# A change to a kernel

A Trainium2 kernel in raw Bass. Each change is traced through the code before it is run; then its result is given, and at the end why.

## The reference

~~~python
import numpy as np
import jax
import jax.numpy as jnp
def _softmax(x, axis=-1):
    return jax.nn.softmax(x, axis=axis)
def _gelu(x):
    return jax.nn.gelu(x, approximate=True)
def _silu(x):
    return jax.nn.silu(x)
def _sigmoid(x):
    return jax.nn.sigmoid(x)
def _layernorm(x, axis=-1, eps=1e-05):
    m = jnp.mean(x, axis=axis, keepdims=True)
    v = jnp.var(x, axis=axis, keepdims=True)
    return (x - m) / jnp.sqrt(v + eps)
def _scatter_add(tgt, idx, src, axis=0):
    return tgt.at[idx].add(src)
def _segment_sum(src, seg, n):
    return jax.ops.segment_sum(src, seg, n)
kernel_name = 'mk_recurrent_d1_jaxref_r4_da2846'
def setup_inputs(seed: int=0):
    np.random.seed(seed)
    _w = jnp.asarray
    def _L0_attn_setup():
        import jax, jax.numpy as jnp
        import numpy as np
        D_IN = 512
        D_OUT = 512
        NUM_HEADS = 16
        HEAD_DIM = D_OUT // NUM_HEADS
        BLOCK_SIZE = 512
        BATCH = 4
        key = jax.random.key(seed)
        k_x, k_q, k_k, k_v, k_o = jax.random.split(key, 5)
        scale = 1.0 / np.sqrt(D_IN)
        return {'x': jax.random.normal(k_x, (BATCH, BLOCK_SIZE, D_IN), dtype=jnp.float32), 'Wq': jax.random.normal(k_q, (D_OUT, D_IN), dtype=jnp.float32) * scale, 'Wk': jax.random.normal(k_k, (D_OUT, D_IN), dtype=jnp.float32) * scale, 'Wv': jax.random.normal(k_v, (D_OUT, D_IN), dtype=jnp.float32) * scale, 'Wo': jax.random.normal(k_o, (D_OUT, D_OUT), dtype=jnp.float32) * scale}
    _L0_attn_in = _L0_attn_setup()
    def _L0_ffn_setup():
        import jax, jax.numpy as jnp
        import numpy as np
        B, S, D, H = (4, 512, 512, 2048)
        def fwht(x):
            orig_shape = x.shape
            n = orig_shape[-1]
            x = x.reshape(-1, n)
            h = 1
            while h < n:
                xb = x.reshape(-1, n // (2 * h), 2, h)
                a = xb[:, :, 0, :]
                b = xb[:, :, 1, :]
                x = jnp.stack([a + b, a - b], axis=2).reshape(-1, n)
                h *= 2
            scale = jnp.asarray(1.0 / np.sqrt(n), dtype=x.dtype)
            return (x * scale).reshape(orig_shape)
        key = jax.random.key(seed)
        kx, k1, k2, k3 = jax.random.split(key, 4)
        x = jax.random.normal(kx, (B, S, D), dtype=jnp.float32)
        W1 = jax.random.normal(k1, (H, D), dtype=jnp.float32) * (1.0 / np.sqrt(D))
        W2 = jax.random.normal(k2, (D, H), dtype=jnp.float32) * (1.0 / np.sqrt(H))
        W3 = jax.random.normal(k3, (H, D), dtype=jnp.float32) * (1.0 / np.sqrt(D))
        return {'x': x, 'W1': W1, 'W2': W2, 'W3': W3}
    _L0_ffn_in = _L0_ffn_setup()
    _d = {'L0_attn_x': _L0_attn_in['x'], 'L0_attn_Wq': _L0_attn_in['Wq'], 'L0_attn_Wk': _L0_attn_in['Wk'], 'L0_attn_Wv': _L0_attn_in['Wv'], 'L0_attn_Wo': _L0_attn_in['Wo'], 'L0_ffn_W1': _L0_ffn_in['W1'], 'L0_ffn_W2': _L0_ffn_in['W2'], 'L0_ffn_W3': _L0_ffn_in['W3']}
    _x0 = _d['L0_attn_x']
    _d['L0_attn_x'] = jax.random.normal(jax.random.fold_in(jax.random.key(seed), 1), (2, 1024, 512), dtype=_x0.dtype)
    del _x0
    return _d
def reference(L0_attn_x, L0_attn_Wq, L0_attn_Wk, L0_attn_Wv, L0_attn_Wo, L0_ffn_W1, L0_ffn_W2, L0_ffn_W3):
    def _L0_attn_ref(x, Wq, Wk, Wv, Wo):
        import jax, jax.numpy as jnp
        import numpy as np
        D_IN = 512
        D_OUT = 512
        NUM_HEADS = 16
        HEAD_DIM = D_OUT // NUM_HEADS
        BLOCK_SIZE = 512
        BATCH = 4
        b, t, _ = x.shape
        def proj(W):
            return (x @ W.T).reshape(b, t, NUM_HEADS, HEAD_DIM).transpose(0, 2, 1, 3)
        q, k, v = (proj(Wq), proj(Wk), proj(Wv))
        scores = jnp.einsum('bhqd,bhkd->bhqk', q, k) / jnp.sqrt(jnp.float32(HEAD_DIM))
        causal = jnp.triu(jnp.ones((t, t), dtype=bool), k=1)
        scores = jnp.where(causal, -jnp.inf, scores)
        attn = jax.nn.softmax(scores, axis=-1)
        ctx = jnp.einsum('bhqk,bhkd->bhqd', attn, v)
        ctx = ctx.transpose(0, 2, 1, 3).reshape(b, t, D_OUT)
        return ctx @ Wo.T
    def _L0_ffn_ref(x, W1, W2, W3):
        import jax, jax.numpy as jnp
        import numpy as np
        B, S, D, H = (4, 512, 512, 2048)
        def fwht(x):
            orig_shape = x.shape
            n = orig_shape[-1]
            x = x.reshape(-1, n)
            h = 1
            while h < n:
                xb = x.reshape(-1, n // (2 * h), 2, h)
                a = xb[:, :, 0, :]
                b = xb[:, :, 1, :]
                x = jnp.stack([a + b, a - b], axis=2).reshape(-1, n)
                h *= 2
            scale = jnp.asarray(1.0 / np.sqrt(n), dtype=x.dtype)
            return (x * scale).reshape(orig_shape)
        up_gate = jnp.einsum('bsd,hd->bsh', x, W1)
        up_lin = jnp.einsum('bsd,hd->bsh', x, W3)
        hidden = jax.nn.silu(up_gate) * up_lin
        hidden = fwht(hidden)
        out = jnp.einsum('bsh,dh->bsd', hidden, W2)
        return out
    x = L0_attn_x
    xn = _layernorm(x, axis=-1)
    s = _L0_attn_ref(xn, L0_attn_Wq, L0_attn_Wk, L0_attn_Wv, L0_attn_Wo)
    g = _silu(_L0_ffn_ref(xn, L0_ffn_W1, L0_ffn_W2, L0_ffn_W3))
    x = x + s * g
    return x
_drawn_inputs = setup_inputs
def setup_inputs(seed=0):
    import zlib
    import numpy as np
    out = dict(_drawn_inputs(seed))
    spreads = {}
    factors = {}
    for name, (base, spread) in spreads.items():
        noise = np.random.default_rng([zlib.crc32(name.encode()), seed]).standard_normal(out[name].shape)
        drawn = base * np.exp(spread * noise) if base else spread * noise
        out[name] = jnp.asarray(drawn.astype(out[name].dtype))
    for name, factor in factors.items():
        out[name] = (out[name] * factor).astype(out[name].dtype)
    return out
~~~

## The kernel

This version passes the check below. Parts that the changes do not touch are left out, as marked.

~~~python
import concourse.bass as bass
from concourse import mybir
from contextlib import ExitStack
import itertools
F32 = mybir.dt.float32
F32R = mybir.dt.float32r
F16 = mybir.dt.float16
BF16 = mybir.dt.bfloat16
ALU = mybir.AluOpType
ACT = mybir.ActivationFunctionType
AX = mybir.AxisListType
P = 128
B, S, D = 2, 1024, 512
HID = 2048
NH, DH = 16, 32
KT = D // P
JT = HID // P
NT = S // P
W = 512
NC = S // W
TPC = W // P
SCALE = float(DH) ** -0.5
# ... lines 23 to 28 stand in the diff
W2_SQUARES = {10: ((0, 0), (0, 1)), 11: ((0, 2), (0, 3))}
W2_SQUARES_OF_V = {5: ((1, 0), (1, 1)), 6: ((1, 2), (1, 3))}
# ... lines 31 to 35 left out
STACK = 3 * DH
# ... lines 37 to 39 left out
NS = len(STEPS)
NP = NS // 2
MAX_ORDER = [7, 0, 5, 1, 6, 2, 4, 3]
NE = 2
SLOTS = NH * NS
DRAIN = 6
CT_AT = 0
FFN_PRE = 8
# ... lines 48 to 55 left out
CTX_AT = [7, 10, 15]
# ... lines 57 to 65 left out
NB = 4
GROUPS = 4
LAST_SLAB_AT = 4
GMM = 3 * KT
FFN_SHARE = [4, 5, 4, 3, 5, 3, 4, 4, 4, 3, 5, 4]
X_PARTS = [(0, 1), (1, 2), (2, 3), (3, 4), (4, 6), (6, 8)]
# ... lines 72 to 74 left out
SCAN_AFTER = {10: (1,), 13: (2, 3)}
SQUARES_AFTER = {8: (0,), 13: (1,)}
# ... lines 77 to 82 stand in the diff
FFN_ALL = NH * GROUPS * GMM
def ffn_upto(g):
    even, last = SLOTS - NS, SLOTS + 2
    if g < even:
        return FFN_PRE + (g + 1) // NS * GROUPS * GMM + sum(FFN_SHARE[:(g + 1) % NS])
    done = FFN_PRE + even * GROUPS * GMM // NS
# ... lines 89 to 96 stand in the diff
    with ctx:
        def sb(name, shape, dt, stack=ctx):
            return stack.enter_context(nc.sbuf_tensor(name, shape, dt))
        def bank(name, banks=1):
            return ctx.enter_context(nc.psum_tensor(name, [P, banks, W], F32))
        def sem(name):
            return ctx.enter_context(nc.semaphore(name))
# ... lines 104 to 116 left out
        stats = sb("stats", [P, NT, 6], F32)
        mv = sb("mv", [P, NT, 2], F32)
# ... lines 119 to 124 stand in the diff
            hidden = sb("hidden", [P, JT, S], F32, r)
        w_hi = [sb(f"w{m}_hi", [P, KT, D], F32R) for m in range(2)]
        w_lo = [sb(f"w{m}_lo", [P, KT, D], F32R) for m in range(2)]
        wv_abs_r = sb("wv_abs_r", [P, KT, D], F32R)
        wv_hi = sb("wv_hi", [P, KT, D], F16)
        wv_lo = sb("wv_lo", [P, KT, D], F16)
        wht_in = [sb(f"wht_in{i}", [P, JT, P], F32) for i in range(2)]
# ... lines 132 to 138 stand in the diff
            widths = [min(W, (c + 1) * W - k * P) for c, k in STEPS]
            with ExitStack() as q:
                xt_hi = sb("xt_hi", [P, KT, S], F32R, q)
                xt_lo = sb("xt_lo", [P, KT, S], F32R, q)
            p_hi = [sb(f"p_hi{u}", [P, widths[2 * u] + widths[2 * u + 1]], F16, r) for u in range(NP)]
            p_lo = [sb(f"p_lo{u}", [P, widths[2 * u] + widths[2 * u + 1]], F16, r) for u in range(NP)]
            squares = sb("squares", [P, 2 * D], F16, r)
            expd = [sb(f"expd{i}", [P, 2 * W], F32, r) for i in range(NE)]
            sb("room_after_p", [P, 4 * KT * S - 2 * sum(widths) - 2 * D - 4 * NE * W], F16, r)
# ... lines 148 to 157 stand in the diff
            x16_hi = sb("x16_hi", [P, KT, S], F16, r)
# ... lines 159 to 166 stand in the diff
            scan = sb("scan", [P, 2, D], F32, r)
# ... lines 168 to 174 stand in the diff
        sb("room_after_g_hi0", [P, JT // 2, D], F16)
        g_lo = [sb("g_lo0", [P, JT // 2, D], F16)]
        sb("room_after_g_lo0", [P, JT // 2, D], F16)
        ct_hi = [sb(f"ct_hi{i}", [P, KT, P], F32R) for i in range(2)]
        ct_lo = [sb(f"ct_lo{i}", [P, KT, P], F32R) for i in range(2)]
# ... lines 180 to 186 stand in the diff
        h_lo = [sb(f"h_lo{i}", [P, JT // 2, P], F16) for i in range(2)]
        x_in = [sb(f"x_in{i}", [P, D], F32) for i in range(2)]
        y = [sb(f"y{i}", [P, D], F32) for i in range(2)]
        F = [bank("f0"), bank("f1")]
        S_PAIR = bank("s", 2)
        SB = [S_PAIR[:, i:i + 1, :] for i in range(2)]
        M = bank("m", 2)
        X = bank("xs")
        O = bank("o")
        const_ready = sem("const_ready")
        had_in = sem("had_in")
        phase_done = sem("phase_done")
        x_loaded = [sem(f"x_loaded{i}") for i in range(len(X_PARTS))]
        weight_in = [sem(f"weight_in{i}") for i in range(5)]
        w2_in = [sem(f"w2_in{i}") for i in range(5)]
        split_hi, split_lo = sem("split_hi"), sem("split_lo")
        stats_done, mv_done, var_done, sqrt_done, newton = (
            sem(n) for n in ("stats_done", "mv_done", "var_done", "sqrt_done", "newton"))
# ... lines 205 to 210 stand in the diff
        wo_in, wo_hi_done, wo_lo_done = sem("wo_in"), sem("wo_hi_done"), sem("wo_lo_done")
        qk_stored = [sem(f"qk_stored{i}") for i in range(NB)]
        wht_loaded = [sem(f"wht_loaded{i}") for i in range(2)]
        wht_step, wht_stored = sem("wht_step"), sem("wht_stored")
        ones_ready, ssq_ready = sem("ones_ready"), sem("ssq_ready")
        stack_in = [sem(f"stack_in{i}") for i in range(3)]
        max_ps, max_done, mt_ps, m_hi_done, m_lo_done, m_in = (
            sem(n) for n in ("max_ps", "max_done", "mt_ps", "m_hi_done", "m_lo_done", "m_in"))
        scores_ps, exp_done, mask_done, p_hi_done, p_lo_done, pv_done = (
            sem(n) for n in ("scores_ps", "exp_done", "mask_done", "p_hi_done", "p_lo_done", "pv_done"))
        max_begun, mask_begun = sem("max_begun"), sem("mask_begun")
        o_copied, rden_done, sum_done, ctx_done = (
            sem(n) for n in ("o_copied", "rden_done", "sum_done", "ctx_done"))
# ... lines 224 to 228 left out
        ct_ps, ct_hi_done, ct_lo_done, attn_ps, attn_done = (
            sem(n) for n in ("ct_ps", "ct_hi_done", "ct_lo_done", "attn_ps", "attn_done"))
        w2_sum, w2_sum_ps, g_scale_step = sem("w2_sum"), sem("w2_sum_ps"), sem("g_scale_step")
        had_ready, w2_hi_done, w2_lo_done = sem("had_ready"), sem("w2_hi_done"), sem("w2_lo_done")
        had_ps, g_hi_done, g_lo_done, g_stored = (
            sem(n) for n in ("had_ps", "g_hi_done", "g_lo_done", "g_stored"))
        g_in = [sem(f"g_in{i}") for i in range(2)]
        h_hi_done = [sem(f"h_hi_done{i}") for i in range(2)]
        h_lo_done = [sem(f"h_lo_done{i}") for i in range(2)]
        h_used = [sem(f"h_used{i}") for i in range(2)]
        silu_t, silu_s = sem("silu_t"), sem("silu_s")
        silu_a = [sem(f"silu_a{i}") for i in range(2)]
        x_again = [sem(f"x_again{i}") for i in range(2)]
# ... lines 242 to 248 stand in the diff
        def weights_loaded(b, i):
            return (b * len(range(i % 5, NQ, 5)) + i // 5 + 1) * 16
# ... lines 251 to 253 left out
        def after(e, s, count):
            if count > 0:
                e.wait_ge(s, count)
# ... lines 257 to 260 left out
        QK_GROUPS = ([(c, m, o) for c in range(NC - 1) for m in range(2) for o in range(KT)]
# ... lines 262 to 266 left out
        def group_bank(g):
            return (F[0], O if g < NQK else SB[0], X if g < NQK else O, F[1])[g % 4][:, 0, :]
# ... lines 269 to 286 left out
        def x16_no(b, t):
# ... lines 288 to 294 stand in the diff
                return M[:].rearrange("p b w -> p (b w)")[:, W - half:W + half], [(0, half), (half, 2 * half)]
            return X[:, 0, 0:(t + 1) * P], [(0, (t + 1) * P)]
        def masked_by_matmul(n, t):
            return 0 < n < NH and t not in MASK_ON_DVE
        def ct_bank(t):
# ... lines 300 to 305 stand in the diff
        def stacks_loaded(n):
            b, j = divmod(n, NH)
# ... lines 308 to 315 stand in the diff
        def masks_upto(n, u):
            return n * (NT // 2) + sum(masked_pair(i) for i in range(u + 1))
        def pair_widths(u):
            return widths[2 * u + 1], widths[2 * u]
# ... lines 320 to 322 left out
        def pair_bank(u):
            w1, w0 = pair_widths(u)
            return S_PAIR[:].rearrange("p b w -> p (b w)")[:, W - w1:W + w0]
# ... lines 326 to 335 left out
        for q in range(0, SLOTS, TPC):
            at = min(q // NS * NS + CTX_AT[q % NS // TPC], SLOTS + 2)
# ... lines 338 to 346 left out
        def _(sp):
            begin_at_one(sp, *y_stored)
# ... lines 349 to 354 stand in the diff
                xv = x[b].rearrange("(t p) d -> p t d", p=P)
                def load_part(i):
                    at = slice(*X_PARTS[i])
                    sp.dma_start(xb[:, at, :], xv[:, at, :]).then_inc(x_loaded[i], 16)
# ... lines 359 to 378 left out
            def project(b):
# ... lines 380 to 385 left out
                    load_slab(1)
# ... lines 387 to 394 stand in the diff
                    if b == 0:
# ... lines 396 to 399 left out
                    if g == FIRST_STACK:
                        for i in range(NB):
                            sp.wait_ge(qk_stored[i], (b * (NQK // NB) + (FIRST_HEAD_GROUP - i) // NB + 1) * QK_STORES)
# ... lines 403 to 407 left out
                for i in range(NB):
                    sp.wait_ge(qk_stored[i], (b + 1) * (NQK // NB) * QK_STORES)
                load_w13(b * NH + 1)
                store_maxima(b * NH)
            def scan_w13(t):
                if t > SCAN_FIRST:
# ... lines 414 to 419 stand in the diff
            def load_w13(n):
                after(sp, w13_lo_done, 4 * n)
# ... lines 422 to 433 stand in the diff
                    n = n0 + j
                    if j + 2 < NH:
                        after(sp, scores_ps, n * NP)
# ... lines 437 to 462 left out
            def tail(b):
                if b == 0:
                    for a in range(0, JT, 2):
# ... lines 466 to 469 left out
                        half, at = divmod(a, JT // 2)
# ... lines 471 to 512 left out
        def _(pool):
# ... lines 514 to 524 left out
            def slab_step(s, st, half, part):
# ... lines 526 to 547 left out
                if n > 1:
                    at = (slice(None), slice(part * n // 2, (part + 1) * n // 2))
                    o, a, c = dv[at][:, :, half, :], sv[at][:, :, 0, :], sv[at][:, :, 1, :]
                else:
                    at = slice(part * h * P // 2, (part + 1) * h * P // 2)
# ... lines 553 to 565 left out
            def w13_low(n, piece):
                pool.wait_ge(w13_hi_done, 2 * n + piece // 2 + 1)
                at = (slice(None), piece // 2, slice(piece % 2 * (D // 2), (piece % 2 + 1) * (D // 2)))
# ... lines 569 to 585 left out
            def heads(b):
                for j in range(NH):
# ... lines 588 to 601 left out
                    for part in range(2):
                        if n < LAST_SLAB_AT - 1:
                            late_steps(1)
                        of = j - LAST_SLAB_AT
# ... lines 606 to 608 left out
            for b in range(B):
                if b > 0:
                    pool.wait_ge(h_used[1], 1 + b * NT)
                pool.memset(vparts[:, :, :, 2 * DH:VN], 1.0).then_inc(ones_ready, 1)
                if b == 0:
# ... lines 614 to 619 stand in the diff
                for piece in range(4):
                    w13_low(b * NH, piece)
# ... lines 622 to 625 left out
        @block.scalar
        def _(act):
# ... lines 628 to 633 stand in the diff
            def root(b, half):
                c = slice(half * TPC, (half + 1) * TPC)
                act.wait_ge(var_done, 2 * b + half + 1)
                act.activation(std[:, c], var[:, c], ACT.Sqrt).then_inc(sqrt_done, 1)
            def xt(b, t):
# ... lines 639 to 641 left out
                act.activation(xt_hi[:, :, t * P:(t + 1) * P], xt_bank(t).rearrange("p (k c) -> p k c", k=KT),
                               ACT.Copy).then_inc(xt_hi_done, 1)
            def x16(b, t):
                act.wait_ge(xt_lo_done, b * NT + t + 1)
                act.activation(x16_hi[:, :, t * P:(t + 1) * P], xt_bank(t).rearrange("p (k c) -> p k c", k=KT),
                               ACT.Copy, scale=X_TOP).then_inc(x16_hi_done, 1)
            def project(b):
                def qk(g):
# ... lines 650 to 657 stand in the diff
                        split_weight(b, i)
# ... lines 659 to 669 stand in the diff
                        xt(b, t)
                    if g - 1 in WV_AT:
# ... lines 672 to 700 left out
            def scale_w13(n, m):
# ... lines 702 to 704 left out
                act.activation(w13[:, m, :], w13[:, m, :], ACT.Copy, scale=w13_scale[:, n % NH:n % NH + 1]
                               ).then_inc(w13_scaled, 1)
            def exp(q):
# ... lines 708 to 714 stand in the diff
                if masked_pair(u):
                    act.wait_ge(mask_done, masks_upto(n, u))
                after(act, pv_done, (n - 1) * NS + 2 * u + 2)
                act.activation(p_hi[u][:], expd[q % NE][:, 0:sum(pair_widths(u))], ACT.Copy
                               ).then_inc(p_hi_done, 1)
            def copy_o(n, c):
                act.wait_ge(pv_done, n * NS + (NS if c else TPC))
# ... lines 722 to 732 left out
            def w13_squares(n):
# ... lines 734 to 738 left out
                act.activation(scan_tile(n) if n else w13_hi[0][:], scan_tile(n), ACT.Square,
                               accum_out=w13_ssq[:, n:n + 1]).then_inc(w13_sum, 1)
            def w2_squares(slab, piece):
# ... lines 742 to 752 left out
                if slab < 2:
                    act.activation(SB[1][:, 0, :], v[:, piece * W:(piece + 1) * W], ACT.Square,
                                   accum_out=w2_ssq[:, column:column + 1]).then_inc(w2_sum, 1)
                else:
                    act.activation(squares[:], v[:, piece * 2 * D:(piece + 1) * 2 * D], ACT.Square,
                                   scale=1.0 if slab == 2 else 4.0,
                                   accum_out=w2_ssq[:, column:column + 1]).then_inc(w2_sum, 1)
            def w13_high(n, m):
                after(act, ffn_ps, (n - 1) * GROUPS)
                act.wait_ge(w13_scaled, 2 * n + m + 1)
                act.activation(w13_hi[n % 2][:, m, :], w13[:, m, :], ACT.Copy).then_inc(w13_hi_done, 1)
            def maxima_hi(n):
                act.wait_ge(mt_ps, n + 1)
                if n - 1 in SUM_PLAN:
                    act.wait_ge(w13_sum_ps, SUM_PLAN[n - 1] + 1)
# ... lines 768 to 774 stand in the diff
                act.wait_ge(split_lo, split_no(b, NQ))
                for i in range(NB):
                    act.wait_ge(qk_stored[i], (b + 1) * (NQK // NB) * QK_STORES)
# ... lines 778 to 809 left out
            def tail(b):
# ... lines 811 to 828 left out
                for t in range(NT):
                    if t >= 1:
                        attn_copy(t - 1)
                    if t < NT:
# ... lines 833 to 836 left out
                        if b == 0:
                            for a in (2 * t, 2 * t + 1):
                                act.wait_ge(had_ps, a + 1)
                                act.activation(g_hi[a // (JT // 2)][:, a % (JT // 2), :], had_bank(a), ACT.Copy,
                                               scale=g_scale[:, a:a + 1]).then_inc(g_hi_done, 1)
# ... lines 842 to 871 left out
        def _(dve):
            begin_at_one(dve, *silu_a)
            def split_weight(b, i):
                dve.wait_ge(split_hi, split_no(b, i) + 1)
                hi, lo = w_hi[i // KT], w_lo[i // KT]
# ... lines 877 to 897 left out
            def scale_wv(b, kt):
                dve.wait_ge(v_scale_step, 2)
                dve.wait_ge(wv_in, (b + 1) * 16)
                dve.tensor_tensor(wv_raw[:, kt, :], wv_raw[:, kt, :], v_scale[:], ALU.mult).then_inc(wv_scaled, 1)
            def split_wv(b, kt):
# ... lines 903 to 910 stand in the diff
                    dve.bn_stats(stats[:, t, :], xb[:, t, :]).then_inc(stats_done, 1)
            def normalise(b, half):
                tiles, c = range(half * TPC, (half + 1) * TPC), slice(half * TPC, (half + 1) * TPC)
# ... lines 914 to 917 left out
                dve.wait_ge(mv_done, (n + 1) * TPC)
                dve.tensor_scalar(var[:, c], mv[:, c, 1], EPS, None, ALU.add).then_inc(var_done, 1)
# ... lines 920 to 931 left out
            def xt(b, t):
                dve.wait_ge(xt_hi_done, b * NT + t + 1)
                at = (slice(None), slice(None), slice(t * P, (t + 1) * P))
                dve.tensor_tensor(xt_lo[at], xt_bank(t).rearrange("p (k c) -> p k c", k=KT),
                                  xt_hi[at].bitcast(F32), ALU.subtract).then_inc(xt_lo_done, 1)
            def x16(b, t):
                dve.wait_ge(x16_hi_done, x16_no(b, t))
                at = (slice(None), slice(None), slice(t * P, (t + 1) * P))
                dve.scalar_tensor_tensor(x16_lo[at], xt_bank(t).rearrange("p (k c) -> p k c", k=KT), X_TOP,
                                         x16_hi[at], ALU.mult, ALU.subtract).then_inc(x16_lo_done, 1)
            def scale_of_w13(n):
                at = (slice(None), tiles_of(n))
                power, scale = (v[at].bitcast(mybir.dt.int32) for v in (w13_pow, w13_scale))
# ... lines 945 to 957 left out
            def scale_of_g():
                power, scale = (v[:].bitcast(mybir.dt.int32) for v in (w2_power, w2_scale))
# ... lines 960 to 979 left out
                dve.tensor_scalar(g_scale[:], w13_unscale[:], h_top_back[:, 0:1], w2_scale[:, 0:1], ALU.mult, ALU.mult
                                  ).then_inc(g_scale_step, 1)
# ... lines 982 to 989 stand in the diff
                    normalise(b, 0)
                    for t in range(TPC):
# ... lines 992 to 998 stand in the diff
                        for i in range(KT, 2 * KT):
# ... lines 1000 to 1005 stand in the diff
                        x16(b, t)
# ... lines 1007 to 1021 left out
                for t in range(NT):
# ... lines 1023 to 1026 left out
                    dve.wait_ge(proj_hi_done, b * NG + g + 1)
                    dve.scalar_tensor_tensor(vparts[:, t, :, 0:DH], heads_of(group_bank(g)), V_BACK,
                                             vparts[:, t, :, DH:2 * DH], ALU.mult, ALU.subtract
                                             ).then_inc(proj_lo_done, 1)
# ... lines 1031 to 1037 stand in the diff
                        if b == 0:
                            scale_of_w13(1)
                for r in range(FIRST_MAX_AT.count(None)):
                    maxima(b * NH + 1, r)
            def maxima(n, r):
# ... lines 1043 to 1046 left out
                bank, _ = max_parts(t)
                if masked_by_matmul(n, t):
                    dve.tensor_reduce(mx[n % 2][:, t:t + 1], bank, axis=AX.X, op=ALU.max).then_inc(max_done, 1)
                    return
                dve.tensor_tensor_reduce(out=bank, in0=bank,
                                         in1=causal[:, S - width:S], scale=1.0, scalar=LOWEST, op0=ALU.add,
# ... lines 1053 to 1059 stand in the diff
                dve.wait_ge(p_hi_done, q + 1)
                dve.tensor_tensor(p_lo[u][:], expd[q % NE][:, 0:sum(pair_widths(u))], p_hi[u][:], ALU.subtract
# ... lines 1062 to 1184 left out
        def _(pe):
# ... lines 1186 to 1201 left out
            def project(b):
                def first_groups():
# ... lines 1204 to 1216 left out
                    pe.wait_ge(xt_hi_done, b * NT + TPC)
                    products(0, 0)
                    pe.wait_ge(xt_lo_done, b * NT + TPC)
# ... lines 1220 to 1225 stand in the diff
                    if g >= 4:
# ... lines 1227 to 1232 stand in the diff
                        pe.wait_ge(xt_lo_done, b * NT + (c + 1) * TPC)
# ... lines 1234 to 1253 left out
                for g in range(2, NG):
                    if g - NQK in MAX_BEFORE:
                        pe.wait_ge(proj_lo_done, b * NG + NQK)
# ... lines 1257 to 1259 left out
                    if g - NQK == MT_BEFORE:
                        transpose_maxima(b * NH)
# ... lines 1262 to 1267 stand in the diff
                        bound_of_v()
                    if b == 0 and g == 3 * KT:
                        transpose_v_scale()
                    if b == 0 and g == NQK:
                        pe.wait_ge(proj_lo_done, NQK - 1)
                        sum_of_squares(0)
                for r in range(FIRST_MAX_AT.count(None)):
# ... lines 1275 to 1280 stand in the diff
                pe.wait_ge(x16_lo_done, x16_no(0, 6))
# ... lines 1282 to 1299 left out
            def maxima(n, r):
# ... lines 1301 to 1309 left out
                if r == 1 and n - 2 in SUM_PLAN:
# ... lines 1311 to 1317 stand in the diff
                if masked_by_matmul(n, t):
                    mm = pe.matmul(bank[:, t * P:(t + 1) * P], ident_b[:], causal[:, S - P:S], start=False, stop=True,
                                   skip_group_check=True)
                mm.then_inc(max_ps, 1)
            def transpose_maxima(n):
                pe.wait_ge(max_done, (n + 1) * NT)
                pe.transpose(X[0:NT, 0, 0:P], mx[n % 2][:], ident[:]).then_inc(mt_ps, 1)
            def scores(q):
                n, u = divmod(q, NP)
                if u == 0:
                    pe.wait_ge(m_in, (n + 1) * 32)
                after(pe, exp_done, q)
                for s in (2 * u + 1, 2 * u):
                    c, k = STEPS[s]
                    start, _, end = score_cols(c, k)
                    bank = SB[0][:, 0, W - (end - start):W] if s % 2 else SB[1][:, 0, 0:end - start]
# ... lines 1334 to 1336 left out
            def context(q):
                n, s = divmod(q, NS)
                c, k = STEPS[s]
                _, need, end = score_cols(c, k)
# ... lines 1341 to 1346 left out
                for t in range(need // P, end // P):
                    at = t * P - need
# ... lines 1349 to 1371 left out
            def heads(b):
# ... lines 1373 to 1375 left out
                def some_ffn(at, upto):
                    while at < upto:
                        j, i = divmod(at, GROUPS * GMM)
                        end = min(GROUPS * GMM, i + upto - at)
# ... lines 1380 to 1509 left out
~~~

## The check

Each version is built for the chip and then run in the instruction-level simulator with its race detector on. The run must end, and the outputs must be finite and agree with the reference within bounds. A version can fail by a data race, a semaphore race, a deadlock, NaN or inf, wrong values, a read of memory that it has not written, or a refusal by the build. The simulator fills memory that was never written with NaN and refuses most reads of bytes that still belong to an earlier tile. The race detector takes semaphore waits and drains, with what follows from them, as order. Queue order serves between TensorE's matmuls and transposes, except in the row-tile case below; on another engine it does not order a compute instruction's write after an earlier compute instruction's read, whatever the distance. It also counts as data races, when nothing orders them, two engines on one PSUM bank and 32-partition quadrant, reads included; two matmuls from different row tiles of one tiling mode into one bank and quadrant; and two Pool instructions in which different Q7 cores both read or both write the same 16 partitions, the cores being counted from each operand's start partition. A wait on an engine's compute instruction covers its earlier compute instructions. Most reads of SBUF or PSUM bytes last written under another tensor's name are refused, padding included.

## Change 1, to the kernel above

~~~diff
--- before.py
+++ after.py
@@ -23,6 +23,7 @@
 EPS = 1e-5
 ONES_AFTER = [3, 4, 5]
 X_TOP = 2048.0
+M_TOP = 4096.0
 H_BACK = 2.0 ** -45
 G_TOP = 8.0 * 2.0 ** -51 * float(HID) ** -0.5
 W2_SUMS = 12
@@ -77,6 +78,7 @@
 SQUARES_OF_V = {4: (2,), 5: (3,)}
 SCAN_FIRST, SCAN_GROUP = 4, 2
 SPLIT_WK_AFTER, ROOT_AFTER = 1, 2
+SUM_OF_WK_AFTER = 5
 BUSY_FIRST, BUSY_LAST = 42, 6
 STATS_AT = [(0, 1), (1, 1)]
 NORM_AT = [(1, 0), (2, 0)]
@@ -89,8 +91,9 @@
     return min(FFN_ALL, done + (FFN_ALL - done) * (g + 1 - even) // (last + 1 - even))
 def ffn_slot(i):
     return next(g for g in range(-1, SLOTS + DRAIN) if ffn_upto(g) > i)
+NQ = 2 * KT
 def build(nc, x, wq, wk, wv, wo, w1w3, w2, hadamard, out):
-    qk_parts = nc.dram_tensor("qk_parts", [4, D, S], F32R, kind="Internal").ap()
+    qk_parts = nc.dram_tensor("qk_parts", [4, D, S], F16, kind="Internal").ap()
     w2b_dram = nc.dram_tensor("w2_butterflied", [JT, P, D], F32, kind="Internal").ap()
     g_dram = nc.dram_tensor("w2_transformed", [2, P, JT, D], F16, kind="Internal").ap()
     ctx = ExitStack()
@@ -119,6 +122,8 @@
         var, std, rstd, tmp = (sb(n, [P, NT], F32) for n in ("var", "std", "rstd", "tmp"))
         w13_scale, w13_half, w13_unscale = (sb(n, [P, JT], F32) for n in ("w13_scale", "w13_half", "w13_unscale"))
         g_scale = sb("g_scale", [P, JT], F32)
+        qk_power, qk_scale, qk_back, qk_ssq = (sb(n, [P, w], F32) for n, w in (
+            ("qk_power", 2), ("qk_scale", 2), ("qk_back", 1), ("qk_ssq", NQ)))
         w2_power, w2_scale, h_top, h_top_back, g_back = (
             sb(n, [P, 1], F32) for n in ("w2_power", "w2_scale", "h_top", "h_top_back", "g_back"))
         with ExitStack() as r:
@@ -132,7 +137,7 @@
         with ExitStack() as r:
             xb = sb("xb", [P, NT, D], F32, r)
         with ExitStack() as r:
-            qk_st = [sb(f"qk_st{i}", [P, 2, S], F32R, r) for i in (1, 2)]
+            qk_st = [sb(f"qk_st{i}", [P, 2, 2 * S], F16, r) for i in (1, 2)]
         wo_hi = sb("wo_hi", [P, KT, D], F32R)
         wo_lo = sb("wo_lo", [P, KT, D], F32R)
         with ExitStack() as r:
@@ -148,10 +153,10 @@
             w13_hi0 = sb("w13_hi0", [P, 2, D], F16, r)
             w13_lo0 = sb("w13_lo0", [P, 2, D], F16, r)
             mx = [sb(f"mx{i}", [P, NT], F32, r) for i in range(2)]
-            m_hi = sb("m_hi", [NT, P], F32R, r)
-            m_lo = sb("m_lo", [NT, P], F32R, r)
+            m_hi = sb("m_hi", [NT, 2 * P], F16, r)[:, 0:P]
+            m_lo = sb("m_lo", [NT, 2 * P], F16, r)[:, 0:P]
             ones_r = sb("ones_r", [P, P], F32R, r)
-            qk_lo3 = sb("qk_lo3", [P, W], F32R, r)
+            qk_lo3 = sb("qk_lo3", [P, 2 * W], F16, r)
             w13_ssq, w13_pow = (sb(n, [P, JT], F32, r) for n in ("w13_ssq", "w13_pow"))
             w2_ssq = sb("w2_ssq", [P, JT], F32, r)
             sb("room_before_x", [P, 2 * D - 2 * NT - 3 * P - W - 3 * JT], F32, r)
@@ -159,8 +164,8 @@
             x16_lo = sb("x16_lo", [P, KT, S], F16, r)
             vparts = sb("vparts", [P, NT, NH, VC], F16, r)
             with ExitStack() as q:
-                qk_hi = [sb(f"qk_hi{i}", [P, W], F32R, q) for i in range(NB)]
-                qk_lo = [*(sb(f"qk_lo{i}", [P, W], F32R, q) for i in range(NB - 1)), qk_lo3]
+                qk_hi = [sb(f"qk_hi{i}", [P, 2 * W], F16, q)[:, 0:W] for i in range(NB)]
+                qk_lo = [t[:, 0:W] for t in (*(sb(f"qk_lo{i}", [P, 2 * W], F16, q) for i in range(NB - 1)), qk_lo3)]
                 had = sb("had", [P, P], F32, q)
             w13_hi = [w13_hi0, sb("w13_hi1", [P, 2, D], F16, r)]
             w13_lo = [w13_lo0, sb("w13_lo1", [P, 2, D], F16, r)]
@@ -168,7 +173,9 @@
             sb("room_before_o", [P, W + 5 * P], F32, r)
             o_sb = [sb(f"o_sb{i}", [P, TPC, VN], F32, r) for i in range(NC)]
             rden = [sb(f"rden{i}", [P, TPC], F32, r) for i in range(NC)]
-            qk_st.insert(0, sb("qk_st0", [P, 2, S], F32R, r))
+            qk_st.insert(0, sb("qk_st0", [P, 2, S], F16, r))
+            qk_squares = sb("qk_squares", [P, D], F32, r)
+        qk_st = [t[:, :, 0:S] for t in qk_st]
         q_st = [t[:, 0, :] for t in qk_st]
         k_st = [t[:, 1, :] for t in qk_st]
         g_hi = [sb("g_hi0", [P, JT // 2, D], F16)]
@@ -180,7 +187,7 @@
         g_hi.append(sb("g_hi1", [P, JT // 2, D], F16))
         sb("room_after_g_hi1", [P, JT // 2, D], F16)
         g_lo.append(sb("g_lo1", [P, JT // 2, D], F16))
-        sb("room_after_g_lo1", [P, JT // 2 * D - P], F16)
+        sb("room_after_g_lo1", [P, JT // 2 * D - 2 * P], F16)
         h_hi = [sb(f"h_hi{i}", [P, JT // 2, P], F16) for i in range(2)]
         w2_hi = [sb(f"w2_hi{i}", [P, D], F32R)[:] for i in range(2)]
         w2_lo = [sb(f"w2_lo{i}", [P, D], F32R)[:] for i in range(2)]
@@ -205,6 +212,7 @@
         xn_done, xt_ps, xt_hi_done, xt_lo_done = (
             sem(n) for n in ("xn_done", "xt_ps", "xt_hi_done", "xt_lo_done"))
         proj_ps, proj_hi_done, proj_lo_done = (sem(n) for n in ("proj_ps", "proj_hi_done", "proj_lo_done"))
+        wqk_sum, wqk_sum_ps, qk_scale_step = sem("wqk_sum"), sem("wqk_sum_ps"), sem("qk_scale_step")
         wv_in, wv_abs, bound_ps, v_scale_step, unscale_ps, unscale_done = (
             sem(n) for n in ("wv_in", "wv_abs", "bound_ps", "v_scale_step", "unscale_ps", "unscale_done"))
         wv_scaled, wv_hi_done, wv_lo_done = sem("wv_scaled"), sem("wv_hi_done"), sem("wv_lo_done")
@@ -242,7 +250,6 @@
         y_done = [sem(f"y_done{i}") for i in range(2)]
         y_stored = [sem(f"y_stored{i}") for i in range(2)]
         block = ctx.enter_context(nc.Block())
-        NQ = 2 * KT
         def split_no(b, i):
             return b * NQ + i
         raw = [*stage, w13[:, 0, :], w13[:, 1, :]]
@@ -288,7 +295,7 @@
             return b * NT + X16_ORDER.index(t) + 1
         def score_cols(c, k):
             need, end = max(c * W, k * P), (c + 1) * W
-            return min(need, end - 2 * P), need, end
+            return need, need, end
         def max_parts(t):
             half = (t + 1) * P // 2
             if t >= TPC:
@@ -300,6 +307,10 @@
             return (X[:, 0, :], M[:, 1, :])[t] if t < 2 else SB[t % 2][:, 0, :]
         def had_bank(a):
             return (X, O)[a % 2][:, 0, :]
+        def wqk_sum_bank(m):
+            return F[1][:, 0, m * KT:(m + 1) * KT]
+        def qk_scale_steps(m):
+            return (4, 9)[m]
         def diagonal(s):
             c, k = STEPS[s]
             return k - c * TPC if k >= c * TPC else None
@@ -308,8 +319,8 @@
             return (b * len(range(j % 3, NH, 3)) + j // 3 + 1) * STACK_LOADS
         def load_stack(sp, n):
             for part, of in enumerate((slice(0, 3, 2), slice(0, 4, 3), slice(1, 3))):
-                sp.dma_start(qk_st[n % NH % 3][part * DH:(part + 1) * DH].bitcast(F32),
-                             qk_parts[of, n % NH * DH:(n % NH + 1) * DH, :].rearrange("w d s -> d w s").bitcast(F32)
+                sp.dma_start(qk_st[n % NH % 3][part * DH:(part + 1) * DH],
+                             qk_parts[of, n % NH * DH:(n % NH + 1) * DH, :].rearrange("w d s -> d w s")
                              ).then_inc(stack_in[n % NH % 3], 16)
         def masked_pair(u):
             return diagonal(2 * u) is not None
@@ -349,6 +360,8 @@
             def load_weight(b, i):
                 if i >= 5:
                     sp.wait_ge(split_lo, split_no(b, i) - 4)
+                    if b == 0:
+                        sp.wait_ge(wqk_sum, i - 4)
                 sp.dma_start(raw[i % 5], (wq, wk)[i // KT][i % KT * P:(i % KT + 1) * P, :]
                              ).then_inc(weight_in[i % 5], 16)
             def load_first(b):
@@ -387,8 +400,7 @@
                 for g, (c, m, o) in enumerate(QK_GROUPS):
                     sp.wait_ge(proj_lo_done, b * NG + g + 1)
                     for part, src in enumerate((qk_hi, qk_lo)):
-                        sp.dma_start(qk_parts[2 * m + part, o * P:(o + 1) * P, c * W:(c + 1) * W].bitcast(F32),
-                                     src[g % NB][:].bitcast(F32)).then_inc(qk_stored[g % NB], 16)
+                        sp.dma_start(qk_parts[2 * m + part, o * P:(o + 1) * P, c * W:(c + 1) * W], src[g % NB][:]).then_inc(qk_stored[g % NB], 16)
                     if b == 0 and g in SLABS:
                         step, slab = SLABS[g]
                         step(slab)
@@ -414,6 +426,7 @@
                     sp.wait_ge(w13_sum, t)
                 elif t == 1:
                     sp.wait_ge(split_lo, NQ)
+                    sp.wait_ge(wqk_sum, NQ)
                 elif t == 2:
                     sp.wait_ge(wv_lo_done, KT)
                 sp.dma_start(scan_tile(t), w1w3[t]).then_inc(scan_in[t % 3], 16)
@@ -422,12 +435,13 @@
                 after(sp, wo_lo_done, n // NH * KT)
                 if n % NH == 0:
                     sp.wait_ge(split_lo, split_no(n // NH, 5))
+                    sp.wait_ge(wqk_sum, 5)
                 sp.dma_start(w13[:], w1w3[n % NH]).then_inc(w13_in, 16)
             def store_maxima(n):
                 sp.wait_ge(m_lo_done, n + 1)
                 for row, part in ((STACK, m_hi), (STACK + 1, m_lo)):
-                    sp.dma_start(q_st[n % NH % 3][row:row + 1, :].rearrange("o (t p) -> o t p", p=P).bitcast(F32),
-                                 part[:].bitcast(F32)).then_inc(m_in, 16)
+                    sp.dma_start(q_st[n % NH % 3][row:row + 1, :].rearrange("o (t p) -> o t p", p=P), part[:]
+                                 ).then_inc(m_in, 16)
             def heads(b):
                 n0 = b * NH
                 for j in range(NH):
@@ -614,6 +628,7 @@
                     pool.memset(ones_r[:].bitcast(F32), 1.0).then_inc(ones_ready, 1)
                     pool.memset(w13_ssq[:], 0.0).then_inc(ssq_ready, 1)
                     pool.memset(w2_ssq[:], 0.0).then_inc(ssq_ready, 1)
+                    pool.memset(qk_ssq[:], 0.0).then_inc(ssq_ready, 1)
                     pool.wait_ge(xn_done, NT)
                     transform_slab(0)
                     transform_slab(1)
@@ -628,6 +643,11 @@
             def split_weight(b, i):
                 act.wait_ge(weight_in[i % 5], weights_loaded(b, i))
                 act.activation(w_hi[i // KT][:, i % KT, :], raw[i % 5], ACT.Copy).then_inc(split_hi, 1)
+            def wqk_squares(i):
+                act.wait_ge(ssq_ready, 3)
+                if i:
+                    act.wait_ge(wqk_sum, i)
+                act.activation(qk_squares[:], raw[i % 5], ACT.Square, accum_out=qk_ssq[:, i:i + 1]).then_inc(wqk_sum, 1)
             def split_wv(b, kt):
                 act.wait_ge(wv_scaled, b * KT + kt + 1)
                 act.activation(wv_hi[:, kt, :], wv_raw[:, kt, :], ACT.Copy, scale=WV_TOP).then_inc(wv_hi_done, 1)
@@ -650,8 +670,10 @@
                     act.wait_ge(proj_ps, b * NG + g + 1)
                     if b > 0 or g >= NB:
                         act.wait_ge(qk_stored[g % NB], (b * NQK + g) // NB * QK_STORES)
-                    act.activation(qk_hi[g % NB][:], group_bank(g), ACT.Copy,
-                                   scale=SCALE if QK_GROUPS[g][1] == 0 else 1.0).then_inc(proj_hi_done, 1)
+                    m = QK_GROUPS[g][1]
+                    act.wait_ge(qk_scale_step, qk_scale_steps(m))
+                    act.activation(qk_hi[g % NB][:], group_bank(g), ACT.Copy, scale=qk_scale[:, m:m + 1]
+                                   ).then_inc(proj_hi_done, 1)
                 if b == 0:
                     root(b, 0)
                     for i in range(KT - 1):
@@ -659,11 +681,15 @@
                     for t in range(TPC):
                         xt(b, t)
                     split_weight(b, KT - 1)
+                    for i in range(KT):
+                        wqk_squares(i)
                 for g in range(NQK):
                     qk(g)
                     if g == SPLIT_WK_AFTER:
                         for i in range(KT, 2 * KT):
                             split_weight(b, i)
+                            if b == 0:
+                                wqk_squares(i)
                     if b == 0 and g == ROOT_AFTER:
                         root(b, 1)
                     for t in XT_AFTER.get(g, ()):
@@ -708,7 +734,8 @@
                 u = q % NP
                 act.wait_ge(scores_ps, q + 1)
                 after(act, p_lo_done, q - NE + 1)
-                act.activation(expd[q % NE][:, 0:sum(pair_widths(u))], pair_bank(u), ACT.Exp).then_inc(exp_done, 1)
+                act.activation(expd[q % NE][:, 0:sum(pair_widths(u))], pair_bank(u), ACT.Exp,
+                               scale=qk_back[:, 0:1]).then_inc(exp_done, 1)
             def probs_hi(q):
                 n, u = divmod(q, NP)
                 act.wait_ge(exp_done, q + 1)
@@ -768,7 +795,7 @@
                 if n - 1 == W2_SUM_AT:
                     act.wait_ge(w2_sum_ps, 1)
                 after(act, m_in, n * 32)
-                act.activation(m_hi[:], X[0:NT, 0, 0:P], ACT.Copy, scale=-1.0).then_inc(m_hi_done, 1)
+                act.activation(m_hi[:], X[0:NT, 0, 0:P], ACT.Copy, scale=-1.0 / M_TOP).then_inc(m_hi_done, 1)
             def heads(b):
                 n0 = b * NH
                 act.preload_act_table(ACT.Exp)
@@ -903,8 +930,25 @@
                 dve.wait_ge(wv_hi_done, b * KT + kt + 1)
                 dve.scalar_tensor_tensor(wv_lo[:, kt, :], wv_raw[:, kt, :], WV_TOP, wv_hi[:, kt, :],
                                          ALU.mult, ALU.subtract).then_inc(wv_lo_done, 1)
-            def statistics(b, half):
-                for t in range(half * TPC, (half + 1) * TPC):
+            def scale_of_qk(m):
+                at, done = slice(m, m + 1), 4 * m
+                power, scale = (v[:, at].bitcast(mybir.dt.int32) for v in (qk_power, qk_scale))
+                dve.wait_ge(wqk_sum_ps, m + 1)
+                dve.tensor_reduce(qk_power[:, at], wqk_sum_bank(m), axis=AX.X, op=ALU.add).then_inc(qk_scale_step, 1)
+                dve.wait_ge(qk_scale_step, done + 1)
+                dve.tensor_scalar(power, power, 1, 0x7F800000, ALU.logical_shift_right, ALU.bitwise_and
+                                  ).then_inc(qk_scale_step, 1)
+                dve.wait_ge(qk_scale_step, done + 2)
+                dve.tensor_scalar(scale, power, 0x7F800000, 0, ALU.bitwise_xor, ALU.bitwise_or
+                                  ).then_inc(qk_scale_step, 1)
+                dve.wait_ge(qk_scale_step, done + 3)
+                dve.tensor_scalar(qk_scale[:, at], qk_scale[:, at], 2.0 ** -57, 2.0 ** 60, ALU.mult, ALU.min
+                                  ).then_inc(qk_scale_step, 1)
+                if m:
+                    dve.scalar_tensor_tensor(qk_back[:], qk_power[:, 0:1], SCALE * 2.0 ** 112, qk_power[:, 1:2],
+                                             ALU.mult, ALU.mult).then_inc(qk_scale_step, 1)
+            def statistics(b, half, skip=0, count=TPC):
+                for t in range(half * TPC + skip, half * TPC + skip + count):
                     for i, (first, _) in enumerate(X_PARTS):
                         if first == t:
                             dve.wait_ge(x_loaded[i], (b + 1) * 16)
@@ -982,8 +1026,9 @@
             def project(b):
                 def qk(g):
                     dve.wait_ge(proj_hi_done, b * NG + g + 1)
-                    ps, hi = group_bank(g), qk_hi[g % NB][:].bitcast(F32)
-                    dve.scalar_tensor_tensor(qk_lo[g % NB][:], ps, SCALE if QK_GROUPS[g][1] == 0 else 1.0, hi,
+                    m = QK_GROUPS[g][1]
+                    dve.wait_ge(qk_scale_step, qk_scale_steps(m))
+                    dve.scalar_tensor_tensor(qk_lo[g % NB][:], group_bank(g), qk_scale[:, m:m + 1], qk_hi[g % NB][:],
                                              ALU.mult, ALU.subtract).then_inc(proj_lo_done, 1)
                 if b == 0:
                     statistics(b, 0)
@@ -992,7 +1037,9 @@
                         xt(b, t)
                     for i in range(KT):
                         split_weight(b, i)
-                    statistics(b, 1)
+                    statistics(b, 1, 0, 2)
+                    scale_of_qk(0)
+                    statistics(b, 1, 2, 2)
                 for g in range(NQK):
                     qk(g)
                     if g == SPLIT_WK_AFTER:
@@ -1000,6 +1047,8 @@
                             split_weight(b, i)
                     if b == 0 and g == ROOT_AFTER:
                         normalise(b, 1)
+                    if b == 0 and g == KT - 1:
+                        scale_of_qk(1)
                     for t in XT_AFTER.get(g, ()):
                         xt(b, t)
                     for t in X16_AFTER.get(g, ()):
@@ -1031,7 +1080,7 @@
                     if b == 0 and t == 0:
                         scale_of_w13(0)
                     if t in ONES_AFTER:
-                        dve.memset(k_st[ONES_AFTER.index(t)][STACK:STACK + 2, :].bitcast(F32), 1.0
+                        dve.memset(k_st[ONES_AFTER.index(t)][STACK:STACK + 2, :], M_TOP
                                    ).then_inc(ones_ready, 1)
                     if t == MT_BEFORE - 1:
                         maxima_lo(b * NH)
@@ -1053,7 +1102,7 @@
                                          op1=ALU.max, accum_out=mx[n % 2][:, t:t + 1]).then_inc(max_done, 1)
             def maxima_lo(n):
                 dve.wait_ge(m_hi_done, n + 1)
-                dve.scalar_tensor_tensor(m_lo[:], X[0:NT, 0, 0:P], -1.0, m_hi[:].bitcast(F32), ALU.mult,
+                dve.scalar_tensor_tensor(m_lo[:], X[0:NT, 0, 0:P], -1.0 / M_TOP, m_hi[:], ALU.mult,
                                          ALU.subtract).then_inc(m_lo_done, 1)
             def probs_lo(q):
                 u = q % NP
@@ -1220,6 +1269,8 @@
                     products(0, 1)
                     products(1, 0)
                     products(1, 1)
+                    if b == 0:
+                        sum_of_wqk(0)
                     products(0, 2).then_inc(proj_ps, 1)
                     products(1, 2).then_inc(proj_ps, 1)
                 def group(g):
@@ -1227,6 +1278,10 @@
                         pe.wait_ge(proj_lo_done, b * NG + g - 3)
                     elif b > 0 and g == 3:
                         pe.wait_ge(silu_a[1], 1 + b * (NT // 2))
+                    if b == 0 and g == 3:
+                        pe.wait_ge(qk_scale_step, 1)
+                    if b == 0 and g == 7:
+                        pe.wait_ge(qk_scale_step, 5)
                     o = group_bank(g)
                     if g < NQK:
                         c, m, r = QK_GROUPS[g]
@@ -1262,6 +1317,8 @@
                         if b == 0:
                             sum_of_squares(1)
                     group(g)
+                    if b == 0 and g == SUM_OF_WK_AFTER:
+                        sum_of_wqk(1)
                     for t in XT_AFTER.get(g, ()):
                         transpose_xn(b, t)
                     if b == 0 and g == BOUND_AFTER:
@@ -1275,6 +1332,12 @@
                     maxima(b * NH + 1, r)
                 pe.wait_ge(proj_lo_done, (b + 1) * NG - 3)
                 ffn(b * NH, 0, FFN_PRE)
+            def sum_of_wqk(m):
+                pe.wait_ge(ones_ready, 2)
+                after(pe, proj_lo_done, 4 * m)
+                pe.wait_ge(wqk_sum, (m + 1) * KT)
+                pe.matmul(wqk_sum_bank(m), ones_r[:].bitcast(F32), qk_ssq[:, m * KT:(m + 1) * KT], start=True, stop=True
+                          ).then_inc(wqk_sum_ps, 1)
             def bound_of_v():
                 pe.wait_ge(ones_ready, 2)
                 pe.wait_ge(xt_lo_done, NT)
@@ -1311,7 +1374,7 @@
                     pe.wait_ge(w13_scale_step, 5 * SUM_PLAN[n - 2] + 1)
                 if r == 1 and n - 2 == W2_SUM_AT:
                     pe.wait_ge(g_scale_step, 1)
-                bank, parts = max_parts(t) if t else (X[:, 0, 0:2 * P], [(0, 2 * P)])
+                bank, parts = max_parts(t)
                 for at, end in parts:
                     mm = pe.matmul(bank[:, at:end], q[0:STACK, t * P:(t + 1) * P], k[0:STACK, at:end],
                                    start=True, stop=True)
~~~

### Trace

1. Hunks in order.
 - M_TOP=4096; SUM_OF_WK_AFTER=5; NQ moved to module level.
 - `qk_parts` becomes F16.
 - New `qk_power, qk_scale, qk_back, qk_ssq`.
 - `qk_st`, `m_hi`, `m_lo`, `qk_hi`, `qk_lo` become F16. All but `qk_st0` keep their byte size through doubled columns and are then sliced.
 - New `qk_squares`; `room_after_g_lo1` is 256 B smaller.
 - Semaphores `wqk_sum, wqk_sum_ps, qk_scale_step`.
 - `score_cols` and `max_parts(0)` lose the 256-column minimum.
 - SP: extra waits on `wqk_sum`; bitcasts dropped.
 - Pool: memset of `qk_ssq`.
 - ACT: `wqk_squares`; scaled q/k copy; Exp with `scale=qk_back`; maxima over M_TOP.
 - DVE: `scale_of_qk`, `statistics` split in two, ones memset to M_TOP.
 - PE: `sum_of_wqk`, writing F[1] columns 0:4 and 4:8.

2. Are the scale arithmetic and the F16 range right? A 512×512 weight of variance 1/512 has a sum of squares near 512. For 512 the bits are 0x44000000. Shifted and masked they give exponent field 68, so power = 2^-59. The xor gives field 187 = 2^60; times 2^-57 it is 8. Just below 512, power is 2^-60 and the scale is 16. Unless the min with 2^60 binds, scale·power = 2^-56, so `qk_back` = SCALE·2^112·power0·power1 is exactly SCALE/(scale0·scale1). Projections near 5 become at most about 80, far below the F16 limit, and the low part is a normal number. The intermediate 2^53 is finite in fp32.

3. Does the maximum survive F16? A raw score near 60 times 256 is about 15000; over 4096 it is below 4. Rows 96 and 97 of q hold hi and lo of -m/4096, and the k rows hold 4096, itself exact in F16. Their product restores -m with about 22 bits. `exp` then multiplies by `qk_back`, so the softmax argument matches the old one. Closed. The value inside `causal` is in omitted lines; too high a maximum from a weak mask would in any case cancel in the normalisation unless it were extreme.

4. Same-engine dependencies in `scale_of_qk`. m=0: reduce (1), waits 1, 2, 3, final step 4. m=1: done=4, reduce makes 5, then 6, 7, 8, and `qk_back` 9. `qk_back` reads `qk_power[:,1:2]`, written at step 6, and the wait for 7 covers it. `qk_scale_steps` is (4, 9), equal to these totals. The Trainium skill's VectorE page says DRAIN does not make a same-engine read-after-write safe; every such read here has a semaphore wait. ACT's Exp has no wait of its own on 9, but ACT waited for 9 at the m=1 groups of the projection.

5. Square sums. `wqk_squares(i)` waits `ssq_ready` 3, which is the third Pool memset, and `wqk_sum` i before rewriting `qk_squares`. PE waits 4, then 8, before reading its four columns, and `ones_ready` 2 for `ones_r`. The matmul is fp32 by fp32 with [128,4] output, legal in PSUM. `wqk_sum` is raised by ACT alone.

6. Who may still use the raw weights? Slot reuse for i=5,6,7 waits `wqk_sum` 1,2,3. Tiles 3 and 4 sit in `w13`, whose load waits 5. `scan_w13(1)` waits 8. Each reader added on ACT is thus covered before the overwriting DMA. In batch 1 all eight are long complete.

7. Bank F[1]. Groups use it at g=3,7,11,15 in the qk part. `sum_of_wqk(0)` goes there while groups 0 and 1 are open in F[0] and O, so its start clears no open accumulation. Group 3 waits `qk_scale_step` 1, the reduce's completion. `sum_of_wqk(1)` waits `proj_lo_done` 4, which means group 3 has been read by DVE and, before that, ACT. Group 7 waits 5, the second reduce. `group_bank` gives X for g=6 and no F[1] between. `xt_bank` is omitted, but group 3 shows no extra transpose-release wait in batch 0.

8. Deadlock at the start? `sum_of_wqk(0)` is before the `products(0, 2)` that raise `proj_ps`. Its inputs need ACT's four squares, which precede ACT's `qk(0)`. DVE reaches `scale_of_qk(0)` after two more statistics, needing only x. SP's `load_weight(5)` waits `wqk_sum` 1, reached once weights 0 to 3 and the xt copies are in; those do not need weight 5. No cycle.

9. Deadlock at the second scale? DVE stops after `qk(3)` for `wqk_sum_ps` 2. PE must pass groups 4 and 5: they wait `proj_lo_done` 1 and 2, already reachable; wk splits were issued after g=1; squares 4 to 7 follow on ACT before `qk(2)`. `sum_of_wqk(1)` needs `proj_lo_done` 4, exactly DVE's four groups. ACT's `qk(4)` waits 9, behind nothing PE needs for this. The remaining question is whether a transpose from `XT_AFTER` at g=3 or 4 waits for an x16 or xt that DVE issues at g=3 behind the scale. Those tables and waits are omitted, so the printed lines show no cycle.

10. Narrower score steps. With start=need, a 128-wide step fills `SB[0][384:512]`; `pair_bank` reads W-w1 to W+w0, exactly the written columns. `max_parts(0)` gives X columns 0:128, as `(t + 1) * P` wants.

11. Layout and names. Doubled F16 tensors have the old byte size, so `room_before_x` still balances. `qk_st0` falls from 8192 to 4096 B and `qk_squares` takes 2048 B of what it left, hence inside its old span and past the q/k overlay. Its users end early in batch 0, and SP's scan wait on `wqk_sum` 8 orders later loads. The tail tensors move down 256 B relative to the attention region, against four new tensors of 8, 8, 4 and 32 B before it, so the end should not grow. Shifted neighbours depend on the omitted VC; no new crossing can be shown. Reads of sliced tensors stop at 0:S, 0:W and 0:P, all written under their names.

12. `load_stack` pairs q_hi/k_hi, q_hi/k_lo, q_lo/k_hi with matching F16 on both sides, and no DMA casts.

13. Forecast: a pass. The riskiest new access is `sum_of_wqk(1)` into F[1], closed by `after(pe, proj_lo_done, 4 * m)` before it and `pe.wait_ge(qk_scale_step, 5)` after it. The residual risk is a cycle through the omitted transpose tables, or an alias shifted by 256 B.

Verdict before the run: it passes the check (chance of passing: 73 in 100).

### Result

The version passed the check. It also gave the right result on a Trainium2 chip.

## Why change 1 passed

A near version produced NaN or inf:

~~~text
NonfiniteError: dt.float32@s_set+128:[[1024, 128], [1, 896]]_acted has 551 nonfinite elements, 0.4804338727678571%
~~~

From that version to this one:

~~~diff
--- before.py
+++ after.py
@@ -79,4 +79,5 @@
 SCAN_FIRST, SCAN_GROUP = 4, 2
 SPLIT_WK_AFTER, ROOT_AFTER = 1, 2
+SUM_OF_WK_AFTER = 5
 BUSY_FIRST, BUSY_LAST = 42, 6
 STATS_AT = [(0, 1), (1, 1)]
@@ -295,5 +296,5 @@
         def score_cols(c, k):
             need, end = max(c * W, k * P), (c + 1) * W
-            return min(need, end - 2 * P), need, end
+            return need, need, end
         def max_parts(t):
             half = (t + 1) * P // 2
@@ -308,5 +309,5 @@
             return (X, O)[a % 2][:, 0, :]
         def wqk_sum_bank(m):
-            return (F[1], X)[m][:, 0, 0:KT]
+            return F[1][:, 0, m * KT:(m + 1) * KT]
         def qk_scale_steps(m):
             return (4, 9)[m]
@@ -734,5 +735,6 @@
                 act.wait_ge(scores_ps, q + 1)
                 after(act, p_lo_done, q - NE + 1)
-                act.activation(expd[q % NE][:, 0:sum(pair_widths(u))], pair_bank(u), ACT.Exp).then_inc(exp_done, 1)
+                act.activation(expd[q % NE][:, 0:sum(pair_widths(u))], pair_bank(u), ACT.Exp,
+                               scale=qk_back[:, 0:1]).then_inc(exp_done, 1)
             def probs_hi(q):
                 n, u = divmod(q, NP)
@@ -1279,5 +1281,5 @@
                     if b == 0 and g == 3:
                         pe.wait_ge(qk_scale_step, 1)
-                    if b == 0 and g == 6:
+                    if b == 0 and g == 7:
                         pe.wait_ge(qk_scale_step, 5)
                     o = group_bank(g)
@@ -1316,5 +1318,5 @@
                             sum_of_squares(1)
                     group(g)
-                    if b == 0 and g == KT - 1:
+                    if b == 0 and g == SUM_OF_WK_AFTER:
                         sum_of_wqk(1)
                     for t in XT_AFTER.get(g, ()):
@@ -1333,5 +1335,5 @@
             def sum_of_wqk(m):
                 pe.wait_ge(ones_ready, 2)
-                after(pe, proj_lo_done, 3 * m)
+                after(pe, proj_lo_done, 4 * m)
                 pe.wait_ge(wqk_sum, (m + 1) * KT)
                 pe.matmul(wqk_sum_bank(m), ones_r[:].bitcast(F32), qk_ssq[:, m * KT:(m + 1) * KT], start=True, stop=True
~~~

The easiest break is the Exp. Queries and keys now leave the projection multiplied by powers of two, and SCALE is no longer in the query copy. The score bank therefore holds the softmax argument times `qk_scale[0]·qk_scale[1]/SCALE`, about 360 to 1450 for weight sums of squares near 512. `scale=qk_back[:, 0:1]` divides that out. `qk_back` is exact, since each scale times its power is 2^-56 and the constant is `SCALE * 2.0 ** 112`.

The near version's Exp lacks this operand. The subtracted maximum is causal, but Exp runs before `mask_done`, so future keys in diagonal steps may exceed it. With a small argument that is harmless; multiplied by hundreds it passes fp32's exponential limit and gives inf. The message fits: `s_set+128` with width 896 is `pair_bank` for widths 384 and 512, the two diagonal steps, and 551 of 128·896 = 114688 elements is 0.4804%. That the 551 are masked cells is likely, since the message does not list them. The rule is arithmetic in the code: a factor put into both operands must leave before the exponential.

The ACT read of `qk_back` is ordered by its earlier wait for `qk_scale_step` 9.

The trace in hindsight. The forecast was right. Steps 2 and 3 decided it: the product of scale and power is 2^-56, and Exp multiplies by `qk_back`, so the argument is the old one. Step 3 did not look at future keys that Exp sees before the mask, where a missing factor first shows as inf. Step 9 left the omitted `XT_AFTER` and transpose waits open, and step 11 the omitted layout; the pass settles both for this version in the simulator, and the chip run gave the right result. Step 3's remark about a weak mask cancelling rested on left-out lines.

To carry over. When matmul operands gain a scale for a narrower dtype, check that it leaves the product before the exponential, above all where an Exp runs before the causal mask, where cells above the subtracted maximum can overflow.
